# Output-projection tiles of the attention loop split into two half-contractions at separate steps, issued as four 32-column pieces, with the tail schedule re-spaced to suit

A Trainium2 kernel in raw Bass, reviewed for correctness before it was run.

## The reference

~~~python
import numpy as np
import jax
import jax.numpy as jnp
def _softmax(x, axis=-1):
    return jax.nn.softmax(x, axis=axis)
def _gelu(x):
    return jax.nn.gelu(x, approximate=True)
def _silu(x):
    return jax.nn.silu(x)
def _sigmoid(x):
    return jax.nn.sigmoid(x)
def _layernorm(x, axis=-1, eps=1e-05):
    m = jnp.mean(x, axis=axis, keepdims=True)
    v = jnp.var(x, axis=axis, keepdims=True)
    return (x - m) / jnp.sqrt(v + eps)
def _scatter_add(tgt, idx, src, axis=0):
    return tgt.at[idx].add(src)
def _segment_sum(src, seg, n):
    return jax.ops.segment_sum(src, seg, n)
kernel_name = 'mk_seq_postln_d1_jaxref_r4_5e6651'
def setup_inputs(seed: int=0):
    np.random.seed(seed)
    _w = jnp.asarray
    def _L0_attn_setup():
        import math
        import jax, jax.numpy as jnp
        import numpy as np
        B, S, DIM, HEADS = (1, 512, 256, 16)
        HEAD_DIM = DIM // HEADS
        key = jax.random.key(seed)
        ks = jax.random.split(key, 6)
        scale = DIM ** (-0.5)
        x = jax.random.normal(ks[0], (B, S, DIM), jnp.float32)
        wq = jax.random.normal(ks[1], (DIM, DIM), jnp.float32) * scale
        wk = jax.random.normal(ks[2], (DIM, DIM), jnp.float32) * scale
        wv = jax.random.normal(ks[3], (DIM, DIM), jnp.float32) * scale
        wo = jax.random.normal(ks[4], (DIM, DIM), jnp.float32) * scale
        pope_bias = -jax.random.uniform(ks[5], (HEADS, HEAD_DIM), jnp.float32) * 3.0
        return {'x': x, 'wq': wq, 'wk': wk, 'wv': wv, 'wo': wo, 'pope_bias': pope_bias}
    _L0_attn_in = _L0_attn_setup()
    def _L0_ffn_setup():
        import math
        import jax, jax.numpy as jnp
        import numpy as np
        D_MODEL = 256
        D_HIDDEN = 1024
        N_EXPERTS = 8
        TOP_K = 2
        CAPACITY_FACTOR = 1.25
        key = jax.random.key(seed)
        ks = jax.random.split(key, 8)
        s = 0.02
        x = jax.random.normal(ks[0], (4, 512, D_MODEL), dtype=jnp.float32)
        router_w = jax.random.normal(ks[1], (D_MODEL, N_EXPERTS), dtype=jnp.float32) * s
        router_b = jnp.zeros((N_EXPERTS,), dtype=jnp.float32)
        w1 = jax.random.normal(ks[2], (N_EXPERTS, D_MODEL, D_HIDDEN), dtype=jnp.float32) * s
        b1 = jnp.zeros((N_EXPERTS, D_HIDDEN), dtype=jnp.float32)
        w2 = jax.random.normal(ks[3], (N_EXPERTS, D_HIDDEN, D_MODEL), dtype=jnp.float32) * s
        b2 = jnp.zeros((N_EXPERTS, D_MODEL), dtype=jnp.float32)
        return {'x': x, 'router_w': router_w, 'router_b': router_b, 'w1': w1, 'b1': b1, 'w2': w2, 'b2': b2}
    _L0_ffn_in = _L0_ffn_setup()
    _d = {'L0_attn_x': _L0_attn_in['x'], 'L0_attn_wq': _L0_attn_in['wq'], 'L0_attn_wk': _L0_attn_in['wk'], 'L0_attn_wv': _L0_attn_in['wv'], 'L0_attn_wo': _L0_attn_in['wo'], 'L0_attn_pope_bias': _L0_attn_in['pope_bias'], 'L0_ffn_router_w': _L0_ffn_in['router_w'], 'L0_ffn_router_b': _L0_ffn_in['router_b'], 'L0_ffn_w1': _L0_ffn_in['w1'], 'L0_ffn_b1': _L0_ffn_in['b1'], 'L0_ffn_w2': _L0_ffn_in['w2'], 'L0_ffn_b2': _L0_ffn_in['b2']}
    _x0 = _d['L0_attn_x']
    _d['L0_attn_x'] = jax.random.normal(jax.random.fold_in(jax.random.key(seed), 1), (4, 1024, 256), dtype=_x0.dtype)
    del _x0
    return _d
def reference(L0_attn_x, L0_attn_wq, L0_attn_wk, L0_attn_wv, L0_attn_wo, L0_attn_pope_bias, L0_ffn_router_w, L0_ffn_router_b, L0_ffn_w1, L0_ffn_b1, L0_ffn_w2, L0_ffn_b2):
    def _L0_attn_ref(x, wq, wk, wv, wo, pope_bias):
        import math
        import jax, jax.numpy as jnp
        import numpy as np
        B, S, DIM, HEADS = (1, 512, 256, 16)
        HEAD_DIM = DIM // HEADS
        B_, S_, C = x.shape
        H = HEADS
        D = C // H
        q = jnp.einsum('bsc,oc->bso', x, wq).reshape(B_, S_, H, D).transpose(0, 2, 1, 3)
        k = jnp.einsum('bsc,oc->bso', x, wk).reshape(B_, S_, H, D).transpose(0, 2, 1, 3)
        v = jnp.einsum('bsc,oc->bso', x, wv).reshape(B_, S_, H, D).transpose(0, 2, 1, 3)
        inv_freqs = 10000.0 ** (-(jnp.arange(D, dtype=jnp.float32) / D))
        pos = jnp.arange(S_, dtype=jnp.float32)
        freqs = pos[:, None] * inv_freqs[None, :]
        bias = jnp.clip(pope_bias, -2.0 * math.pi, 0.0)
        freqs_with_bias = freqs[None, :, :] + bias[:, None, :]
        q_mag = jax.nn.softplus(q)
        k_mag = jax.nn.softplus(k)
        qp = freqs[None, None, :, :]
        kp = freqs_with_bias[None, :, :, :]
        q_embed = jnp.stack([q_mag * jnp.cos(qp), q_mag * jnp.sin(qp)], axis=-1).reshape(B_, H, S_, 2 * D)
        k_embed = jnp.stack([k_mag * jnp.cos(kp), k_mag * jnp.sin(kp)], axis=-1).reshape(B_, H, S_, 2 * D)
        scores = jnp.einsum('bhsd,bhtd->bhst', q_embed, k_embed) / D ** 0.5
        attn = jax.nn.softmax(scores, axis=-1)
        out = jnp.einsum('bhst,bhtd->bhsd', attn, v)
        out = out.transpose(0, 2, 1, 3).reshape(B_, S_, C)
        return jnp.einsum('bsc,oc->bso', out, wo)
    def _L0_ffn_ref(x, router_w, router_b, w1, b1, w2, b2):
        import math
        import jax, jax.numpy as jnp
        import numpy as np
        D_MODEL = 256
        D_HIDDEN = 1024
        N_EXPERTS = 8
        TOP_K = 2
        CAPACITY_FACTOR = 1.25
        B, T, D = x.shape
        N = B * T
        E = N_EXPERTS
        capacity = max(1, math.ceil(N / E * CAPACITY_FACTOR))
        x_flat = x.reshape(N, D)
        logits = x_flat.astype(jnp.float32) @ router_w + router_b
        gates = jax.nn.softmax(logits, axis=-1)
        _, topk_idx = jax.lax.top_k(gates, TOP_K)
        expert_mask = jax.nn.one_hot(topk_idx, E, dtype=jnp.int32).sum(1)
        pos = jnp.cumsum(expert_mask, axis=0) - 1
        expert_mask = expert_mask * (pos < capacity)
        valid = expert_mask > 0
        pos_c = jnp.where(valid, pos, capacity)
        e_idx = jnp.broadcast_to(jnp.arange(E), (N, E))
        dispatched = x_flat[:, None, :] * valid[:, :, None].astype(x.dtype)
        buf = jnp.zeros((E, capacity + 1, D), x.dtype).at[e_idx.ravel(), pos_c.ravel()].add(dispatched.reshape(N * E, D))
        buf = buf[:, :capacity]
        h = jax.nn.gelu(jnp.einsum('ecd,edh->ech', buf, w1) + b1[:, None, :], approximate=False)
        out = jnp.einsum('ech,ehd->ecd', h, w2) + b2[:, None, :]
        pos_g = jnp.minimum(pos_c, capacity - 1)
        gathered = out[e_idx, pos_g]
        weights = (gates * valid).astype(x.dtype)
        y = jnp.einsum('ned,ne->nd', gathered, weights)
        return y.reshape(B, T, D)
    x = L0_attn_x
    x = _layernorm(x + _L0_attn_ref(x, L0_attn_wq, L0_attn_wk, L0_attn_wv, L0_attn_wo, L0_attn_pope_bias), axis=-1)
    x = _layernorm(x + _L0_ffn_ref(x, L0_ffn_router_w, L0_ffn_router_b, L0_ffn_w1, L0_ffn_b1, L0_ffn_w2, L0_ffn_b2), axis=-1)
    return x
_drawn_inputs = setup_inputs
def setup_inputs(seed=0):
    import zlib
    import numpy as np
    out = dict(_drawn_inputs(seed))
    spreads = {'L0_ffn_router_b': (0.0, 0.473), 'L0_ffn_b1': (0.0, 0.8), 'L0_ffn_b2': (0.0, 0.4)}
    factors = {}
    for name, (base, spread) in spreads.items():
        noise = np.random.default_rng([zlib.crc32(name.encode()), seed]).standard_normal(out[name].shape)
        drawn = base * np.exp(spread * noise) if base else spread * noise
        out[name] = jnp.asarray(drawn.astype(out[name].dtype))
    for name, factor in factors.items():
        out[name] = (out[name] * factor).astype(out[name].dtype)
    return out
~~~

## The kernel before

This version passed the check below.

Parts that the change does not touch are left out, as marked.

~~~python
from contextlib import ExitStack
import concourse.bass as bass
from concourse import mybir
F32 = mybir.dt.float32
F32R = mybir.dt.float32r
BF16 = mybir.dt.bfloat16
I32 = mybir.dt.int32
ALU = mybir.AluOpType
ACT = mybir.ActivationFunctionType
AX = mybir.AxisListType
P = 128
BATCH, SEQ, DIM, HEADS = 4, 1024, 256, 16
HD = DIM // HEADS
EXPERTS, HIDDEN = 8, 1024
TOKENS = BATCH * SEQ
CAP = -(-TOKENS * 5 // (EXPERTS * 4))
SLOTS = EXPERTS * CAP
EPS = 1e-5
PI = 3.1415927410125732
KC = DIM // P
TB = SEQ // P
GH = 4
GROUPS = HEADS // GH
HALF = SEQ // 2
STEPS = 2 * TB
NG = BATCH * GROUPS
NSTEP = NG * STEPS
ROWS = 2 * HD
TERMS = ((0, 0), (0, 1), (1, 0))
BOUND = 60.0
ST = CAP // P
HK = HIDDEN // P
CH = CAP // 2
GATES = DIM
TOKEN = DIM + EXPERTS
WIDE = TOKEN + 1
OOB = 2 * SLOTS
def misc_schedule():
    at = {}
    def put(s, job):
        at.setdefault(s, []).append(job)
    for i in range(4):
        put(-10 + i, ("qk", 0, i))
# ... lines 44 to 46 left out
    put(-5, ("norms", 0))
    put(-3, ("count", 0))
    put(21, ("norms", 1))
    put(24, ("count", 1))
    put(66, ("fold", 0))
    for b in range(BATCH - 1):
        s0 = STEPS * GROUPS * b
        for i in range(4):
            put(s0 + (22, 30, 38, 46)[i], ("qk", 2 * b + 2, i))
            put(s0 + (54, 62, 70, 78)[i], ("qk", 2 * b + 3, i))
        for i in range(TB):
            put(s0 + ((41, 42, 43, 44, 45, 49, 50, 52) if b else (36, 37, 41, 42, 43, 45, 49, 50))[i], ("v", b + 1, i))
        for c, s in ((2 * b + 2, s0 + 56), (2 * b + 3, s0 + 84)):
            put(s, ("norms", c))
            put(s + 3, ("count", c))
    for u, (b, t0, t1) in enumerate(UNITS):
        s0, t = STEPS * GROUPS * (b + 1), TAIL[u]
        for n, s in enumerate(t.get("tile", ())):
            put(s0 + s, ("tile", u, t0 + n))
        put(s0 + t["place"], ("place", u))
    return at
def softplus_steps(at):
    hosts = {4: 5, 5: 9, 6: 13, 7: 17}
    for b in range(BATCH - 1):
        s0 = STEPS * GROUPS * b
        for i in range(4):
            hosts[8 * b + 8 + i] = s0 + (30, 38, 46, 49)[i]
            hosts[8 * b + 12 + i] = s0 + (62, 70, 75, 79)[i]
    return hosts
UNITS = [(b, 0, TB) for b in range(BATCH - 1)] + [(BATCH - 1, 0, TB // 2), (BATCH - 1, TB // 2, TB)]
ORDER = [(blk // 2, blk % 2) for blk in range(2 * NG - 4)] + [(NG - 2, 0), (NG - 1, 0), (NG - 2, 1), (NG - 1, 1)]
LOOP = dict(tile=(10, 11, 12, 13, 15, 18, 19, 21), rstd=22, norm=24, exp=27, pairs=(25, 26, 29, 33), top=28,
            place=34)
TAIL = [LOOP] * (BATCH - 1) + [
    dict(tile=(-10, -9, -7, -6), rstd=-4, norm=-4, pairs=(-4, -3), exp=-3, top=-3, place=0),
    dict(place=1)]
def build(nc, x_d, xT_d, wq_d, wk_d, wv_d, wo_d, bias_d, wr_d, br_d, w1_d, b1_d, w2_d, b2_d,
          trig_d, ident_d, tri_d, blocks_d, rev_d, base_d, blank_d, number_d, wop_d, woz_d, tile_d, out):
    jobs = misc_schedule()
    soft_at = softplus_steps(jobs)
    first, last = min(jobs), NSTEP + TAIL[-1]["place"] + 1
    number, n = {}, 0
    for s in range(first, last + 1):
        for job in jobs.get(s, ()):
            number[job] = n
            n += 1
    split_d = nc.dram_tensor("split_scratch", (2, BATCH, 2, HEADS, 2 * HD, SEQ), F32).ap()
    disp_d = nc.dram_tensor("dispatched", (SLOTS, WIDE), F32).ap()
    sum_d = nc.dram_tensor("sum_scratch", (TOKENS + CAP, DIM), F32).ap()
    with ExitStack() as both:
        sb2 = lambda name, shape, dt=F32: both.enter_context(nc.sbuf_tensor(name, shape, dt))
        ident = sb2("ident", [P, P])
        area_k = sb2("area_k", [P, KC * 2 * SEQ])
        area_q = sb2("area_q", [P, 2, 2, SEQ], F32R)
        area_s = sb2("area_s", [P, 2 * 2 * 2 * HALF], F32R)
        areas = (area_k, area_q, area_s)
        attention(nc, jobs, soft_at, number, first, last, x_d, xT_d, wq_d, wk_d, wv_d, wo_d, bias_d, wr_d,
                  br_d, trig_d, ident_d, tri_d, blocks_d, rev_d, base_d, blank_d, number_d, wop_d, woz_d, w1_d,
                  w2_d, split_d, disp_d, sum_d, ident, areas, out)
        experts(nc, w1_d, b1_d, w2_d, b2_d, tile_d, disp_d, sum_d, ident, areas, out)
def weight_views(areas):
    area_k, area_q, area_s = areas
    raw1 = area_k[:, 0:KC * HIDDEN].rearrange("p (k n) -> p k n", k=KC)
    raw2 = area_k[:, KC * HIDDEN:].rearrange("p (k n) -> p k n", k=HK)
    w1s = area_s[:].rearrange("p (s k n) -> p s k n", s=2, k=KC)
    w2s = area_q[:].rearrange("p s a n -> p s (a n)").rearrange("p s (k n) -> p s k n", k=HK)
    return raw1, raw2, w1s, w2s
def attention(nc, jobs, soft_at, number, first, last, x_d, xT_d, wq_d, wk_d, wv_d, wo_d, bias_d, wr_d, br_d,
              trig_d, ident_d, tri_d, blocks_d, rev_d, base_d, blank_d, number_d, wop_d, woz_d, w1_d, w2_d,
              split_d, disp_d, sum_d, ident, areas, out):
    with ExitStack() as ctx:
        sb = lambda name, shape, dt=F32: ctx.enter_context(nc.sbuf_tensor(name, shape, dt))
        sem = lambda name: ctx.enter_context(nc.semaphore(name))
        area_k, area_q, area_s = areas
        qtrig = sb("qtrig", [P, 2, SEQ])[:]
        ktrig = area_k[:].rearrange("p (k t n) -> p k t n", k=KC, t=2)
        raw1, raw2, w1s, w2s = weight_views(areas)
        wqks = [sb(f"wqk_{n}", [P, 2, KC, DIM], F32R) for n in ("hi", "lo")]
        wvs = [sb(f"wv_{n}", [P, KC, TOKEN], F32R) for n in ("hi", "lo")]
        woT = sb("woT", [P, KC, TOKEN])
        woz = sb("woz", [P, TOKEN])
        wr = sb("wr", [P, KC, EXPERTS])
        br = sb("br", [P, EXPERTS])
        tri = sb("tri", [P, P], BF16)
        ones = sb("ones", [P, P], BF16)
        blocks = sb("blocks", [P, P], BF16)
        square = sb("square", [P, 4, HALF], BF16)
        rev = sb("rev", [P, TB, EXPERTS])
        slot_base = sb("slot_base", [P, TB, EXPERTS])
# ... lines 136 to 143 left out
        tops = sb("tops", [P, 1])
        pairs = sb("pairs", [1, P])
        flags = sb("flags", [1, NG // 2], I32)
        stacks = [area_q[:], sb("stacks1", [P, 2, 2, SEQ], F32R)[:]]
        qst, kst = [[stack[:, qk] for stack in stacks] for qk in range(2)]
# ... lines 149 to 151 left out
        NPB, NSB = 4, 3
# ... lines 153 to 177 left out
        scatter_idx = sb("scatter_idx", [P, 2, TB], I32)
        gmax = sb("gmax", [P, 2 * GH * TB])
        gneg = sb("gneg", [P, GH * TB])
        grow = sb("grow", [GH * TB, P], F32R)
        spsum = [ctx.enter_context(nc.psum_tensor(f"spsum{i}", [P, 2, HALF], F32)) for i in range(NSB)]
        opsum = ctx.enter_context(nc.psum_tensor("opsum", [P, HALF], F32))
        misc = ctx.enter_context(nc.psum_tensor("misc", [P, HALF], F32))
# ... lines 185 to 200 left out
        s_full, s_free = sem("s_misc_full"), sem("s_misc_free")
        s_abs, s_soft = sem("s_abs"), sem("s_soft")
        s_split = sem("s_split")
        s_direct = [sem(f"s_direct{i}") for i in range(4)]
        s_first = [sem(f"s_first{i}") for i in range(4)]
        s_store = [sem(f"s_store{i}") for i in range(4)]
        s_square, s_top, s_flag = sem("s_square"), sem("s_top"), sem("s_flag")
        s_fill = [sem(f"s_fill{i}") for i in range(2)]
        s_score, s_exp, s_pv = sem("s_score"), sem("s_exp"), sem("s_pv")
        s_ofree, s_norm, s_aT, s_last = sem("s_ofree"), sem("s_onorm"), sem("s_aT"), sem("s_last_tile")
        s_scaled, s_cross = sem("s_scaled"), [sem(f"s_cross{n}") for n in range(2)]
        s_var, s_rstd, s_x1 = sem("s_var"), sem("s_rstd"), sem("s_x1")
        s_logit, s_gexp, s_mask, s_idx = sem("s_logit"), sem("s_gexp"), sem("s_mask"), sem("s_idx")
        s_scat, s_x1d, s_x1l = sem("s_scat"), sem("s_x1d"), sem("s_x1d_last")
        s_again, s_plain = sem("s_again"), sem("s_plain")
        s_scaled_pair, s_base_last = sem("s_scaled_pair"), sem("s_base_last")
        s_base = [sem(f"s_base{i}") for i in range(2)]
        last_plain = qtrig.rearrange("p k n -> p (k n)").rearrange("p (t d) -> p t d", t=TB)
        g_full, g_free, g_row = sem("s_gen_full"), sem("s_gen_free"), sem("s_gen_row")
        GEN = 2 * GH * TB
        NCONST = 8
        SPLIT_X = (14, 22)
        block = ctx.enter_context(nc.Block(no_gpsimd_drain=True))
        early = sum(len(jobs.get(s, ())) for s in range(first, 0))
        late = sum(len(jobs.get(s, ())) for s in range(first, NSTEP + 1))
        banks = [misc, *(b[:, n, :] for b in spsum for n in range(2))]
        def bank(job):
            n = number[job]
            if n < early:
                kind, _, i = (*job, 0)[:3]
                if (kind, i) == ("v", TB - 1):
                    return opsum
                return banks[{"qk": i, "v": (4, 5, 6, 0, 1, 4, 5)[i % 7], "norms": 2, "count": 3}[kind]]
            return banks[(n - late) % len(banks)] if n >= late else misc
        def last_bank(t):
            n = t - TB // 2
            return spsum[(2, 0)[n // 2]][:, n % 2, :]
        def jobs_at(s):
            return jobs.get(s, ())
        def raw_of(u):
            return (oden, onorm)[u - 2] if u in (2, 3) else raws[u % 2]
        def soft_of(u):
            return prob[u - 2][:, 0:HALF] if u in (2, 3) else softs[u % 2]
        def split_of(u):
            return aTs[u - 2].rearrange("p k n -> p (k n)").bitcast(F32R).rearrange(
                "p (s t n) -> p s t n", s=2, t=2) if u in (2, 3) else split[u % 2]
        def x_parts(b):
            return aTs[b % 2][:].bitcast(F32R), x_lo
        def softplus_at(s):
            return [u for u in sorted(soft_at) if soft_at[u] == s]
        def splits_at(s):
            return softplus_at(s - 1)
        def sums_at(s, part):
            if s in [NSTEP - n * TB + (1, 1, 2)[part] for n in (1, 2)]:
                return s // TB - 1
            s -= (2, 3, 5)[part]
            return s // TB - 1 if TB <= s < NSTEP - 2 * TB and s % TB == 0 else None
        rows_ready = [0]
        for u, (_, t0, t1) in enumerate(UNITS):
            rows_ready.append(rows_ready[-1] + ((t1 - t0) // 2 if "pairs" in TAIL[u] else 1))
        def pairs_at(s):
            return [(u, i) for u, (b, t0, t1) in enumerate(UNITS) for i in range((t1 - t0) // 2)
                    if "pairs" in TAIL[u] and s == STEPS * GROUPS * (b + 1) + TAIL[u]["pairs"][i]]
        def tail_at(s, what):
            for u, (b, _, _) in enumerate(UNITS):
                if s == STEPS * GROUPS * (b + 1) + TAIL[u].get(what, TB * NSTEP):
                    return u
# ... lines 268 to 300 left out
        def _(sp):
            sp.dma_start(ang[:, 0, :], bias_d).then_inc(s_bias, 16)
            sp.dma_start(wqk[:, 0], wq_d).then_inc(s_wqk[0], 16)
            sp.dma_start(xT[:, :, 0:HALF], xT_d[0][:, :, 0:HALF]).then_inc(s_xfirst[0], 16)
            sp.dma_start(wqk[:, 1], wk_d).then_inc(s_wqk[1], 16)
            sp.dma_start(qtrig[:, :, 0:HALF], trig_d[:, :, 0:HALF]).then_inc(s_trig[0], 16)
            sp.dma_start(wr[:], wr_d).then_inc(s_wr, 16)
            sp.dma_start(xT[:, :, HALF:], xT_d[0][:, :, HALF:]).then_inc(s_xfirst[1], 16)
            sp.dma_start(qtrig[:, :, HALF:], trig_d[:, :, HALF:]).then_inc(s_trig[1], 16)
            sp.dma_start(wv[:, :, 0:DIM], wv_d).then_inc(s_wv, 16)
            sp.dma_start(tri_f[:], tri_d).then_inc(s_const, 16)
            sp.dma_start(blocks_f[:], blocks_d).then_inc(s_const, 16)
            sp.dma_start(ident[:], ident_d).then_inc(s_const, 16)
            sp.dma_start(woT[:, :, 0:DIM], wo_d).then_inc(s_const, 16)
            sp.dma_start(br[:], br_d.to_broadcast((P, EXPERTS))).then_inc(s_const, 16)
            sp.dma_start(blank, blank_d).then_inc(s_blank, 16)
            sp.dma_start(rev[:].rearrange("p t e -> p (t e)"), rev_d).then_inc(s_const, 16)
# ... lines 318 to 323 left out
            def fill_direct(i):
                qk, cols = i % 2, slice(HALF * (i // 2), HALF * (i // 2 + 1))
                for part, ready in ((0, s_hi), (1, s_split)):
                    sp.wait_ge(ready, i + 1)
                    for t in range(2):
                        sp.dma_start(stacks[0][t:P:2, qk, part, cols].bitcast(F32),
                                     split_of(i)[0:GH * HD, part, t].bitcast(F32)).then_inc(s_direct[i], 16)
            def fill(grp):
                b, h0, par = grp // GROUPS, GH * (grp % GROUPS), grp % 2
                for i in range(4):
                    stored(sp, grp // 2, i)
                if grp >= 2:
                    sp.wait_ge(s_score, 2 * STEPS * (grp - 1))
                for qk in range(2):
                    for part in range(2):
# ... lines 339 to 342 left out
            def fill_crossed():
                grp, par = NG - 1, (NG - 1) % 2
                b, h0 = grp // GROUPS, GH * (grp % GROUPS)
                for i in range(4):
                    stored(sp, grp // 2, i)
                sp.wait_ge(s_score, 2 * STEPS * (grp - 1))
                for n in range(2):
                    cols = slice(HALF * n, HALF * (n + 1))
# ... lines 351 to 366 left out
            def gather_heads(blk):
# ... lines 368 to 370 left out
                if b and blk % (2 * GROUPS) < 2:
                    sp.wait_ge(s_full, number["qk", 2 * b + 1, 2 * qh + 1] + 1)
                for j in range(GH):
                    r = (g % 2) * GH * HD + HD * j
                    sp.dma_start(aTs[b % 2][r:r + HD, g // 2, HALF * qh:HALF * (qh + 1)],
                                 onorm[32 * j:32 * j + HD, :]).then_inc(s_aT, 16)
            for i in range(4):
                fill_direct(i)
            add_maxima(0)
            fill(1)
            for grp in range(NG):
# ... lines 382 to 391 left out
                if grp % GROUPS == 0 and b < BATCH - 1:
                    if b == 0:
                        sp.wait_ge(s_full, number["qk", KC - 1, 3] + 1)
                        sp.wait_ge(s_wparts, 2)
                    stored_plain(sp, b - 1)
                    sp.dma_start(x_half, xT_d[b + 1][:, :, 0:HALF]).then_inc(s_xhalf, 16)
                if grp == NG - 2:
                    stored_plain(sp, BATCH - 1)
                    sp.dma_start(x_half, xT_d[BATCH - 1][:, :, HALF:]).then_inc(s_xlast, 16)
                if grp == 1:
                    sp.dma_start(ress[0][:, :, 0:DIM], x_d[0]).then_inc(s_res, 16)
                if grp % GROUPS == 1 and b:
                    if b == 1:
                        sp.wait_ge(s_full, number["fold", 0] + 1)
                        sp.wait_ge(s_zero, 32)
                        sp.wait_ge(s_wparts, 1)
                    if b >= 2:
                        sp.wait_ge(s_scat, 16 * 2 * TB * (b - 1))
                        sp.wait_ge(s_x1d, 16 * (b - 1))
                    sp.dma_start(ress[b % 2][:, :, 0:DIM], x_d[b]).then_inc(s_res, 16)
                if grp == NG - 1:
                    sp.wait_ge(s_hi, NG * 2)
                    sp.dma_start(raw1, w1_d[0].rearrange("(k p) n -> p k n", p=P)).then_inc(s_w0, 16)
                    sp.dma_start(raw2, w2_d[0].rearrange("(k p) n -> p k n", p=P)).then_inc(s_w0, 16)
                gather_heads(2 * grp)
                if grp % GROUPS == 0 and b < BATCH - 1:
                    sp.wait_ge(s_xparts, 2 * b + 1)
                    sp.dma_start(x_half, xT_d[b + 1][:, :, HALF:]).then_inc(s_xhalf, 16)
            for u in range(len(UNITS)):
                if UNITS[u][0] == BATCH - 1:
# ... lines 422 to 427 left out
        def _(pool):
# ... lines 429 to 444 left out
            def split_rest(c, i):
                u = 4 * c + i
                raw = raws[u % 2]
                pool.wait_ge(s_raw, u + 1)
                pool.wait_ge(s_full, number["norms", c - 1] + 1)
                pool.tensor_tensor(square[:, i], raw[:], raw[:], ALU.mult).then_inc(s_square, 1)
                pool.wait_ge(s_hi, u + 1)
# ... lines 452 to 466 left out
            def split_x(b, half):
# ... lines 468 to 471 left out
                else:
                    pool.wait_ge(s_full, number["qk", 2 * b - 1, 2 * half + 1] + 1)
                    pool.wait_ge(s_full, number["tile", b - 2, TB // 2 * (half + 1) - 1] + 1)
                pool.wait_ge(s_xhalf, 16 * (n + 1))
                pool.tensor_copy(high, x_half).then_inc(s_xhigh, 1)
# ... lines 477 to 515 left out
            def normalise(blk):
                if blk:
                    pool.wait_ge(s_aT, 16 * GH * blk)
                pool.wait_ge(s_sums, 2 * blk + 2)
                pool.tensor_tensor(onorm[:], oraw[:], oden[:], ALU.mult).then_inc(s_norm, 1)
# ... lines 521 to 553 left out
        def _(act):
# ... lines 555 to 562 left out
            def softplus(u):
                soft = soft_of(u)
                if u < 4:
                    act.wait_ge(s_full, number["qk", 0, u] + 1)
                    chained(act.activation(soft[:], bank(("qk", 0, u))[:], ACT.Abs))
                else:
# ... lines 569 to 574 left out
            def first_values(i):
                act.wait_ge(s_full, number["v", 0, i] + 1)
                act.wait_ge(s_clear, 1)
                src = bank(("v", 0, i))
# ... lines 579 to 610 left out
            for s in range(last + 1):
# ... lines 612 to 620 left out
                if s == NSTEP:
                    weight_halves()
                if (u := tail_at(s, "rstd")) is not None:
                    rstd_guess(u)
                if (u := tail_at(s, "exp")) is not None:
                    gates_exp(u)
            u = len(UNITS) - 1
# ... lines 628 to 635 left out
            act.wait_ge(s_x1, rows_ready[-1])
            act.wait_ge(s_full, number["tile", BATCH - 2, TB - 1] + 1)
            for t in range(TB):
                ins = act.mul(last_plain[:, t, :], ress[(BATCH - 1) % 2][:, t, 0:DIM], again[:, BATCH - 1, t:t + 1])
            ins.then_inc(s_plain, 1)
        @block.tensor
        def _(pe):
            def begin(job):
                n, kind, i = number[job], job[0], job[-1]
                if n >= late:
                    pe.wait_ge(s_free, max(n - len(banks) + 1, late))
                elif n >= early:
                    pe.wait_ge(s_free, n)
                elif kind == "v" and i in (5, 6):
                    pe.wait_ge(s_vcopy, i - 4)
                elif kind == "v" and i >= 3:
                    pe.wait_ge(s_free, min(i - 2, 3))
                elif kind in ("norms", "count"):
                    pe.wait_ge(s_free, 3 if kind == "norms" else 4)
            def x_loaded(b, half):
                if b:
                    pe.wait_ge(s_wparts, 2)
                    pe.wait_ge(s_xparts, 2 * (b - 1) + half + 1)
                else:
                    pe.wait_ge(s_xfirst[half], 16)
            def run(job):
                kind, c, i = (*job, 0)[:3]
                misc = bank(job)
                begin(job)
                if kind == "qk":
                    ct, qk, half = c % KC, i % 2, i // 2
                    pe.wait_ge(s_wqk[qk], 16)
                    x_loaded(c // KC, half)
                    for k in range(KC if c >= KC else 0):
                        for n, (a, b) in enumerate(TERMS):
                            ins = pe.matmul(misc[:], wqks[a][:, qk, k, P * ct:P * (ct + 1)],
                                            x_parts(c // KC)[b][:, k, HALF * half:HALF * (half + 1)],
                                            start=k == 0 and n == 0, stop=k == KC - 1 and n == 2)
                    for k in range(KC if c < KC else 0):
                        ins = pe.matmul(misc[:], wqk[:, qk, k, P * ct:P * (ct + 1)],
                                        xT[:, k, HALF * half:HALF * (half + 1)],
                                        start=k == 0, stop=k == KC - 1)
                elif kind == "v":
                    pe.wait_ge(s_wv, 16)
                    pe.wait_ge(s_centred, 1)
                    x_loaded(c, i // (TB // 2))
                    for k in range(KC if c else 0):
                        for n, (a, b) in enumerate(TERMS):
                            ins = pe.matmul(misc[:, 0:TOKEN], x_parts(c)[a][:, k, P * i:P * (i + 1)],
                                            wvs[b][:, k, :], start=k == 0 and n == 0,
                                            stop=k == KC - 1 and n == 2)
                    for k in range(0 if c else KC):
                        ins = pe.matmul(misc[:, 0:TOKEN], xT[:, k, P * i:P * (i + 1)], wv[:, k, :],
                                        start=k == 0, stop=k == KC - 1)
                elif kind == "norms":
                    pe.wait_ge(s_setup, 1)
                    pe.wait_ge(s_square, 4 * c + 4)
                    for j in range(4):
                        ins = pe.matmul(misc[32 * j:32 * (j + 1), :], blocks[:, 0:P:4], square[:, j],
                                        start=True, stop=True)
                elif kind == "count":
                    pe.wait_ge(s_top, c + 1)
                    ins = pe.matmul(misc[0:1, 0:P], tops[:], ident[:], start=True, stop=True)
                elif kind == "fold":
                    pe.wait_ge(s_wop, 32)
                    pe.wait_ge(s_wparts, 1)
                    for k in range(KC + 1):
                        for d in range(KC):
                            for part in range(2):
                                ins = pe.matmul(misc[:, EXPERTS * k:EXPERTS * (k + 1)], wop[:, d, P * k:P * (k + 1)],
                                                wvs[part][:, d, DIM:].bitcast(F32), start=d == 0 and part == 0,
                                                stop=d == KC - 1 and part == 1)
                elif kind == "tile":
                    b = UNITS[c][0]
                    pe.wait_ge(s_aT, 16 * GH * (2 * GROUPS * (b + 1) if b < BATCH - 1 else 2 * NG - 2))
                    for k in range(KC):
                        ins = pe.matmul(misc[:, 0:TOKEN], aTs[b % 2][:, k, P * i:P * (i + 1)], woT[:, k, :],
                                        start=k == 0, stop=k == KC - 1)
                elif kind == "place":
                    pe.wait_ge(s_mask, c + 1)
                    _, t0, t1 = UNITS[c]
                    pos = misc[:, 0:(t1 - t0) * EXPERTS].rearrange("p (t e) -> p t e", e=EXPERTS)
                    pe.matmul(pos, tri[:], mask[:, t0:t1], start=True, stop=False)
                    for t in range(t0, t1 - 1):
                        pe.matmul(pos[:, t - t0 + 1:, :], ones[:],
                                  mask[:, t:t + 1, :].to_broadcast((P, t1 - 1 - t, EXPERTS)),
                                  start=False, stop=False)
                    ins = pe.matmul(pos, ones[:],
                                    before[:].unsqueeze(1).to_broadcast((P, t1 - t0, EXPERTS)),
                                    start=False, stop=True)
                ins.then_inc(s_full, 1)
            def group(grp, shifted):
                s0 = STEPS * grp
                groups = (grp,) if grp < NG - 2 else (grp, grp + 1)
                if shifted:
                    if grp:
                        values(s0 - 1)
                    for g in groups:
                        row_maxima(g, s0)
                else:
                    for g in groups:
                        pe.sem_inc(g_full, GEN + 1)
                if grp == 0 and not shifted:
                    idle_products(pe, banks[3][:, 0:P], ident, 3)
                    pe.wait_ge(s_direct[0], 64)
                    pe.wait_ge(s_direct[1], 64)
                    pe.wait_ge(s_vcopy, TB)
                for s in range(s0, s0 + STEPS * len(groups)):
                    if s == TB // 2 and not shifted:
                        filled(pe, 0)
                    if s == NSTEP - 3 * TB and not shifted:
                        pe.wait_ge(s_cross[0], 64)
                    if s == NSTEP - 3 * TB + TB // 2 and not shifted:
                        pe.wait_ge(s_cross[1], 64)
                    scores(s, shifted)
                    for job in jobs_at(s):
                        run(job)
                    if s > s0 or s and not shifted:
                        values(s - 1)
            branched = {}
            def choose(grp):
                pe.wait_ge(s_flag, grp // 2 + 1)
                flag = pe.value_load(flags[0:1, grp // 2:grp // 2 + 1], min_val=0, max_val=P)
                branched[grp] = nc.cur_bb
                pe.br_cond(flag > 0, f"shifted{grp}", f"plain{grp}")
                with nc.body(f"plain{grp}", valid_engines=[pe.engine]):
                    group(grp, False)
                    pe.br(f"joined{grp}")
                nc.switch_bb(f"joined{grp}")
            def aside(grp):
                with nc.body(f"shifted{grp}", parent=branched[grp], valid_engines=[pe.engine]):
                    group(grp, True)
                    pe.br(f"joined{grp}")
            def row_maxima(grp, s0):
                par = grp % 2
                pe.wait_ge(s_free, sum(len(jobs_at(i)) for i in range(first, s0)))
                filled(pe, grp)
                base = (GEN + 2) * grp
                for j in range(GH):
                    rows = slice(ROWS * j, ROWS * (j + 1))
                    for t in range(TB):
                        for half in range(2):
                            m = (j * TB + t) * 2 + half
                            if base + m:
                                pe.wait_ge(g_free, base + m)
                            for i, (a, b) in enumerate(TERMS):
                                ins = pe.matmul(misc[:], qst[par][rows, a, P * t:P * (t + 1)],
                                                kst[par][rows, b, HALF * half:HALF * (half + 1)],
                                                start=i == 0, stop=i == 2)
                            ins.then_inc(g_full, 1)
                pe.wait_ge(g_free, base + GEN + 1)
                pe.transpose(misc[0:GH * TB, 0:P], gneg[:], ident[:]).then_inc(g_full, 1)
                pe.wait_ge(g_row, 16 * GH * (grp + 1))
                pe.wait_ge(s_krow, 1)
            def scores(s, shifted):
                (grp, qh), kt = ORDER[s // TB], s % TB
                par = grp % 2
                cols = slice(HALF * qh, HALF * (qh + 1))
                for i, (a, b) in enumerate(TERMS):
                    for j in range(GH):
                        rows, u = slice(ROWS * j, ROWS * (j + 1)), 2 * s + j // 2
# ... lines 797 to 803 left out
                if shifted:
                    for j in range(GH):
# ... lines 806 to 808 left out
                        if j % 2 == 1:
                            ins.then_inc(s_score, 1)
            def values(s):
                (grp, _), kt = ORDER[s // TB], s % TB
                b, h0 = grp // GROUPS, GH * (grp % GROUPS)
                if s % (STEPS * GROUPS) == 0:
                    pe.wait_ge(s_free, number["v", b, TB - 1] + 1)
                pe.wait_ge(s_exp, 2 * s + 2)
                if kt == 0 and s >= TB:
# ... lines 818 to 823 left out
            def last_tokens(t):
                tok = slice(P * t, P * (t + 1))
                pe.wait_ge(s_aT, 16 * GH * (2 * NG - 4))
                pe.wait_ge(s_xlast, 16)
                pe.matmul(last_bank(t)[:, 0:TOKEN], aTs[1][:, 0, tok], woT[:, 0, :], start=True, stop=False)
# ... lines 829 to 831 left out
            def last_heads(t):
                if t > TB // 2:
                    last_tokens(t)
                pe.wait_ge(s_aT, 16 * GH * (2 * NG - 1))
                tok = slice(P * t, P * (t + 1))
                pe.matmul(last_bank(t)[:, 0:TOKEN], aTs[1][0:P // 2, 1, tok], woT[0:P // 2, 1, :],
                          start=False, stop=False)
            def last_group(t):
                n = t - TB // 2
                pe.wait_ge(s_norm, 2 * NG + n // 2)
                pe.matmul(last_bank(t)[:, 0:TOKEN], onorm[:, P * n:P * (n + 1)], woz[:], start=False, stop=True
                          ).then_inc(s_last, 1)
# ... lines 844 to 884 left out
        def _(dve):
# ... lines 886 to 973 left out
            def round_high(u):
# ... lines 975 to 977 left out
                tell(dve.tensor_copy(split[u % 2][:, 0], embs[u % 2][:]), s_hi)
            def read_out(job):
                kind, c, i = (*job, 0)[:3]
                misc = bank(job)
                if kind == "place":
                    gates(c)
                dve.wait_ge(s_full, number[job] + 1)
                if kind == "qk":
                    u = 4 * c + i
# ... lines 987 to 1040 left out
            def last_outputs():
# ... lines 1042 to 1044 left out
                link(dve.stream_shuffle(oden[:], opsum[:], [HD] * 32))
                dve.wait_ge(s_aT, 16 * GH * blk)
                for half in range(2):
                    cols = slice(HALF // 2 * half, HALF // 2 * (half + 1))
                    link(dve.reciprocal(oden[:, cols], oden[:, cols]))
                    tell(dve.tensor_tensor(onorm[:, cols], opsum[:, cols], oden[:, cols], ALU.mult), s_norm)
            def last_unit():
                u = len(UNITS) - 1
                b, t0, t1 = UNITS[u]
                T = slice(t0, t1)
# ... lines 1055 to 1066 left out
                top_two(u)
            def norm(u):
                b, t0, t1 = UNITS[u]
                link(dve.tensor_copy(ress[b % 2][:, t0:t1, TOKEN],
# ... lines 1071 to 1137 left out
            def general_maxima(grp):
                dve.wait_ge(s_flag, grp // 2 + 1)
                flag = dve.value_load(flags[0:1, grp // 2:grp // 2 + 1], min_val=0, max_val=P)
                with dve.If(flag > 0):
                    full, free = (GEN + 1) * grp, (GEN + 2) * grp
                    for m in range(GEN):
                        dve.wait_ge(g_full, full + m + 1)
                        dve.tensor_reduce(gmax[:, m:m + 1], misc[:], AX.X, ALU.max).then_inc(g_free, 1)
                    dve.wait_ge(g_free, free + GEN)
                    dve.tensor_reduce(gneg[:], gmax[:].rearrange("p (m h) -> p m h", h=2), AX.X, ALU.max,
                                      negate=True).then_inc(g_free, 1)
                    dve.wait_ge(g_full, full + GEN + 1)
                    dve.tensor_copy(grow[:], misc[0:GH * TB, 0:P]).then_inc(g_free, 1)
                    dve.wait_ge(g_free, free + GEN + 2)
                with dve.Else():
# ... lines 1153 to 1182 left out
            second_scale(BATCH - 1)
def idle_products(pe, bank, square, count):
    for _ in range(count):
        pe.matmul(bank, square[:], square[:], start=True, stop=True)
# ... lines 1187 to 1191 left out
def experts(nc, w1_d, b1_d, w2_d, b2_d, tile_d, disp_d, sum_d, ident, areas, out):
    with ExitStack() as ctx:
        sb = lambda name, shape, dt=F32: ctx.enter_context(nc.sbuf_tensor(name, shape, dt))
        sem = lambda name: ctx.enter_context(nc.semaphore(name))
# ... lines 1196 to 1208 left out
        NH = 3
# ... lines 1210 to 1218 left out
        LAST = EXPERTS - 1
        hp = [ctx.enter_context(nc.psum_tensor(f"hp{i}", [P, 2, HALF], F32)) for i in range(2)]
        yp = [ctx.enter_context(nc.psum_tensor(f"yp{i}", [P, HALF], F32)) for i in range(2)]
        tp = [ctx.enter_context(nc.psum_tensor(f"tp{i}", [P, HALF], F32)) for i in range(2)]
# ... lines 1223 to 1313 left out
        def _(pe):
            def turn(e, t):
# ... lines 1316 to 1325 left out
                ins.then_inc(s_turn, 1)
            def high_part(e, t, first, end):
                n = ST * e + t
                if first == 0 and n >= 2:
                    pe.wait_ge(s_z, n - 1)
                for m in range(first, end):
                    if t == 0:
                        pe.wait_ge(s_hhi, HK * e + m + 1)
                    pe.matmul(yp[n % 2][:].rearrange("p (s d) -> p s d", s=2),
                              hids[:, 0, m, P * t:P * (t + 1)], w2s[e % 2][:, :, m, :],
                              start=m == 0, stop=False)
            def low_part(e, t, first, end):
                n = ST * e + t
                for m in range(first, end):
# ... lines 1340 to 1563 left out
def kernel(L0_attn_x, L0_attn_wq, L0_attn_wk, L0_attn_wv, L0_attn_wo, L0_attn_pope_bias,
# ... lines 1565 to 1580 left out
    arrays = {
# ... lines 1582 to 1594 left out
        "trig": np.ascontiguousarray(np.tile(trig, (P // HD, 1, 1))),
# ... lines 1596 to 1598 left out
        "rev": np.tile(EXPERTS - e, (P, TB)).astype(np.float32),
        "base": np.tile(e * CAP - 1, (P, TB)).astype(np.float32),
# ... lines 1601 to 1604 left out
        "tile": np.tile(P * np.arange(ST, dtype=np.float32), (P, 1)),
    }
    nc = bacc.Bacc("TRN2", target_bir_lowering=False, num_devices=1)
    args = [nc.dram_tensor(f"in_{n}", a.shape, mybir.dt.from_np(a.dtype), kind="ExternalInput").ap()
            for n, a in arrays.items()]
    out = nc.dram_tensor("out", (BATCH, SEQ, DIM), F32, kind="ExternalOutput").ap()
# ... lines 1611 to 1614 left out
~~~

## The change

Each token tile of the output projection inside the attention loop used to run as one burst of two full-width matmuls in a single step. The new version opens a tile at one step with the first half of the contraction and closes it at the next step with the second half, so that less TensorE work lands between two score steps. Each half is issued as four matmuls of 32 tokens, each writing its own 32-partition strip of the PSUM bank. The schedules of the tail work and of `SPLIT_X` move later to match.

~~~diff
--- before.py
+++ after.py
@@ -64,8 +64,15 @@
         for n, s in enumerate(t.get("tile", ())):
             put(s0 + s, ("tile", u, t0 + n))
         put(s0 + t["place"], ("place", u))
     return at
+def opened_early():
+    at = {}
+    for u, (b, t0, _) in enumerate(UNITS):
+        t = TAIL[u]
+        for n, s in enumerate(t.get("open", ())):
+            at[STEPS * GROUPS * (b + 1) + s] = ("tile", u, t0 + n)
+    return at
 def softplus_steps(at):
     hosts = {4: 5, 5: 9, 6: 13, 7: 17}
     for b in range(BATCH - 1):
         s0 = STEPS * GROUPS * b
@@ -74,16 +81,19 @@
             hosts[8 * b + 12 + i] = s0 + (62, 70, 75, 79)[i]
     return hosts
 UNITS = [(b, 0, TB) for b in range(BATCH - 1)] + [(BATCH - 1, 0, TB // 2), (BATCH - 1, TB // 2, TB)]
 ORDER = [(blk // 2, blk % 2) for blk in range(2 * NG - 4)] + [(NG - 2, 0), (NG - 1, 0), (NG - 2, 1), (NG - 1, 1)]
-LOOP = dict(tile=(10, 11, 12, 13, 15, 18, 19, 21), rstd=22, norm=24, exp=27, pairs=(25, 26, 29, 33), top=28,
-            place=34)
-TAIL = [LOOP] * (BATCH - 1) + [
+LOOP = dict(open=(10, 12, 14, 16, 18, 20, 23, 25), tile=(11, 13, 15, 17, 19, 21, 24, 26), rstd=27, norm=28, exp=31,
+            pairs=(29, 32, 33, 34), top=33, place=36)
+TAIL = [LOOP] * (BATCH - 2) + [
+    dict(open=(10, 12, 14, 16, 18, 20, 22, 24), tile=(11, 13, 15, 17, 19, 21, 23, 25), rstd=26, norm=27, exp=29,
+         pairs=(28, 30, 31, 32), top=30, place=34),
     dict(tile=(-10, -9, -7, -6), rstd=-4, norm=-4, pairs=(-4, -3), exp=-3, top=-3, place=0),
     dict(place=1)]
 def build(nc, x_d, xT_d, wq_d, wk_d, wv_d, wo_d, bias_d, wr_d, br_d, w1_d, b1_d, w2_d, b2_d,
           trig_d, ident_d, tri_d, blocks_d, rev_d, base_d, blank_d, number_d, wop_d, woz_d, tile_d, out):
     jobs = misc_schedule()
+    opened = opened_early()
     soft_at = softplus_steps(jobs)
     first, last = min(jobs), NSTEP + TAIL[-1]["place"] + 1
     number, n = {}, 0
     for s in range(first, last + 1):
@@ -99,9 +109,9 @@
         area_k = sb2("area_k", [P, KC * 2 * SEQ])
         area_q = sb2("area_q", [P, 2, 2, SEQ], F32R)
         area_s = sb2("area_s", [P, 2 * 2 * 2 * HALF], F32R)
         areas = (area_k, area_q, area_s)
-        attention(nc, jobs, soft_at, number, first, last, x_d, xT_d, wq_d, wk_d, wv_d, wo_d, bias_d, wr_d,
+        attention(nc, jobs, opened, soft_at, number, first, last, x_d, xT_d, wq_d, wk_d, wv_d, wo_d, bias_d, wr_d,
                   br_d, trig_d, ident_d, tri_d, blocks_d, rev_d, base_d, blank_d, number_d, wop_d, woz_d, w1_d,
                   w2_d, split_d, disp_d, sum_d, ident, areas, out)
         experts(nc, w1_d, b1_d, w2_d, b2_d, tile_d, disp_d, sum_d, ident, areas, out)
 def weight_views(areas):
@@ -110,9 +120,9 @@
     raw2 = area_k[:, KC * HIDDEN:].rearrange("p (k n) -> p k n", k=HK)
     w1s = area_s[:].rearrange("p (s k n) -> p s k n", s=2, k=KC)
     w2s = area_q[:].rearrange("p s a n -> p s (a n)").rearrange("p s (k n) -> p s k n", k=HK)
     return raw1, raw2, w1s, w2s
-def attention(nc, jobs, soft_at, number, first, last, x_d, xT_d, wq_d, wk_d, wv_d, wo_d, bias_d, wr_d, br_d,
+def attention(nc, jobs, opened, soft_at, number, first, last, x_d, xT_d, wq_d, wk_d, wv_d, wo_d, bias_d, wr_d, br_d,
               trig_d, ident_d, tri_d, blocks_d, rev_d, base_d, blank_d, number_d, wop_d, woz_d, w1_d, w2_d,
               split_d, disp_d, sum_d, ident, areas, out):
     with ExitStack() as ctx:
         sb = lambda name, shape, dt=F32: ctx.enter_context(nc.sbuf_tensor(name, shape, dt))
@@ -218,9 +228,9 @@
         last_plain = qtrig.rearrange("p k n -> p (k n)").rearrange("p (t d) -> p t d", t=TB)
         g_full, g_free, g_row = sem("s_gen_full"), sem("s_gen_free"), sem("s_gen_row")
         GEN = 2 * GH * TB
         NCONST = 8
-        SPLIT_X = (14, 22)
+        SPLIT_X = (18, 27)
         block = ctx.enter_context(nc.Block(no_gpsimd_drain=True))
         early = sum(len(jobs.get(s, ())) for s in range(first, 0))
         late = sum(len(jobs.get(s, ())) for s in range(first, NSTEP + 1))
         banks = [misc, *(b[:, n, :] for b in spsum for n in range(2))]
@@ -657,12 +667,24 @@
                     pe.wait_ge(s_wparts, 2)
                     pe.wait_ge(s_xparts, 2 * (b - 1) + half + 1)
                 else:
                     pe.wait_ge(s_xfirst[half], 16)
+            def tile_part(job, k):
+                _, u, i = job
+                b = UNITS[u][0]
+                if k == 0:
+                    begin(job)
+                    pe.wait_ge(s_aT, 16 * GH * (2 * GROUPS * (b + 1) if b < BATCH - 1 else 2 * NG - 2))
+                for j in range(GH):
+                    tok = P * i + 32 * j
+                    ins = pe.matmul(bank(job)[32 * j:32 * (j + 1), 0:TOKEN], aTs[b % 2][:, k, tok:tok + 32],
+                                    woT[:, k, :], start=k == 0, stop=k == KC - 1)
+                return ins
             def run(job):
                 kind, c, i = (*job, 0)[:3]
                 misc = bank(job)
-                begin(job)
+                if kind != "tile":
+                    begin(job)
                 if kind == "qk":
                     ct, qk, half = c % KC, i % 2, i // 2
                     pe.wait_ge(s_wqk[qk], 16)
                     x_loaded(c // KC, half)
@@ -705,13 +727,10 @@
                                 ins = pe.matmul(misc[:, EXPERTS * k:EXPERTS * (k + 1)], wop[:, d, P * k:P * (k + 1)],
                                                 wvs[part][:, d, DIM:].bitcast(F32), start=d == 0 and part == 0,
                                                 stop=d == KC - 1 and part == 1)
                 elif kind == "tile":
-                    b = UNITS[c][0]
-                    pe.wait_ge(s_aT, 16 * GH * (2 * GROUPS * (b + 1) if b < BATCH - 1 else 2 * NG - 2))
-                    for k in range(KC):
-                        ins = pe.matmul(misc[:, 0:TOKEN], aTs[b % 2][:, k, P * i:P * (i + 1)], woT[:, k, :],
-                                        start=k == 0, stop=k == KC - 1)
+                    for k in range(1 if job in opened.values() else 0, KC):
+                        ins = tile_part(job, k)
                 elif kind == "place":
                     pe.wait_ge(s_mask, c + 1)
                     _, t0, t1 = UNITS[c]
                     pos = misc[:, 0:(t1 - t0) * EXPERTS].rearrange("p (t e) -> p t e", e=EXPERTS)
@@ -747,8 +766,10 @@
                         pe.wait_ge(s_cross[0], 64)
                     if s == NSTEP - 3 * TB + TB // 2 and not shifted:
                         pe.wait_ge(s_cross[1], 64)
                     scores(s, shifted)
+                    if s in opened:
+                        tile_part(opened[s], 0)
                     for job in jobs_at(s):
                         run(job)
                     if s > s0 or s and not shifted:
                         values(s - 1)
~~~

## The check

The check is the build for the chip, then a run in the instruction-level simulator with its race detector on. The run must end, and the outputs must be finite and agree with the reference within bounds. The ways it can end:

A. it passes
B. a data race: two accesses to the same memory (SBUF, PSUM or DRAM) that nothing orders, a PSUM bank conflict among them
C. a semaphore race: a wait that different increments can meet, or an increment or clear that is not ordered with a wait and can change what the wait sees
D. deadlock or hang: instructions wait on each other for ever, whether the build finds the cycle, the simulator stops, or the run times out
E. NaN or inf turns up in an output or on the way
F. wrong values: finite, but they differ from the reference by more than the check allows
G. a read of memory that was never written or still holds another tile's data, or an access out of bounds
H. the build refuses the kernel: no space, an operand or instruction that the hardware rules do not allow, or a check of the builder such as low-precision accumulation
I. the chip stops the program with an error

## The review, before the run

**Bank `misc` and the `s_free` handshake (most risk).** Between `early` and `late`, every job uses the one bank `misc`. `begin` does `elif n >= early: pe.wait_ge(s_free, n)`, so job n starts only after jobs 0 to n-1 have all been read out. This is sound only if TensorE issues jobs in number order. Numbers follow the step of the "tile" entry, but an opened tile now calls `begin` at its "open" step. `group` places that call ahead of the step's own jobs:

`if s in opened: tile_part(opened[s], 0)`, then `for job in jobs_at(s): run(job)`.

No lower-numbered job may therefore sit at the open step, or ahead of the tile in the closing step's list.

The constants are TB = 8, STEPS = 16, GROUPS = 4, so a batch is 64 steps. Unit 0 has s0 = 64. Jobs of the b = 0 pass that spill past step 63 are:
- `("qk", 3, 2)` at 70 and `("qk", 3, 3)` at 78, which are relative 6 and 14;
- `("norms", 3)` at 84, relative 20;
- `("count", 3)` at 87, relative 23.

`LOOP["open"]` contains 14, 20 and 23. The old tile steps 10, 11, 12, 13, 15, 18, 19, 21 avoided all three.

Trace of unit 0:
- Step 74 opens tile 0 and step 75 closes it, with no job between. Safe.
- Steps 76 and 77 do the same for tile 1. Safe.
- Step 78 has `opened[78] = ("tile", 0, 2)`, which closes at 79, and `jobs_at(78)` holds `("qk", 3, 3)`. If the qk job has number N, the tile has N+1.
- `tile_part` runs first and waits for `s_free >= N+1`, which needs job N to have been read out.
- Job N is issued by TensorE after this wait. VectorE's `read_out` of job N sits on `dve.wait_ge(s_full, number[job] + 1)`. Neither side can move.

Both the plain and the shifted branch run this code, so the flag does not matter. The visible handshake gives one `s_free` increment per job. `row_maxima` waits for exactly the number of earlier jobs, and `values` waits for `number["v", b, TB - 1] + 1`. No spare increment would let the wait through.

Swapping the two statements would cure 14, 20 and 23 in `LOOP`. It would not cure unit 2, where tile 6 opens at 22 and closes at 23. `("count", 7)` is at 128 + 87 = 192 + 23 and is put in the list before the tile.

**Accumulation between open and close.** The Trainium skill's PSUM page makes `start` clear bits per bank and 32-partition quadrant. Four starts on four different quadrants do not disturb each other. The first two tiles have no foreign write between their halves.

**Completion.** Only the last matmul (k = 1, j = 3) carries `s_full`. Matmuls complete in order, so one increment covers all eight. The count per job is unchanged.

**aTs.** The `s_aT` wait moves with k = 0 and is unchanged in value. The pool's overwrite still waits for `number["tile", b - 2, ...] + 1` in `s_full`. `SPLIT_X = (18, 27)` follows the closes of tile 3 (17) and tile 7 (26).

**Unopened tiles of unit 3.** `range(1 if job in opened.values() else 0, KC)` starts at 0, and `begin` is called once at k = 0. Safe.

**Shapes and numerics.** The stationary slice is [128, 32], the moving operand [128, 264] and the output [32, 264]. 264 fp32 columns fit a bank. The 32-partition output form is already used by "norms", though in bf16. The sum per element keeps its two terms in the same order.

**Least trust:** the open call at step 78, ahead of `("qk", 3, 3)`.

A 3%, B 2%, C 1%, D 89%, E 0%, F 2%, G 0%, H 3%, I 0%.

Forecast: D.

## The result

The version deadlocked.

~~~text
DeadlockException: Deadlock detected!
simulate(): machine quiescent with 5 timeline(s) still parked — deadlock:
  core 0 I-2130: parked on SemWait { wait: SyncWait { sync_type: semaphore, id: 158, ant_name: Some("s_score"), wait_mode: sem_ge_imm, wait_value: Some(159), wait_reg: None }, receive_overhead_ns: 4 }
  core 0 I-21781: parked on SemWait { wait: SyncWait { sync_type: semaphore, id: 136, ant_name: Some("s_misc_full"), wait_mode: sem_ge_imm, wait_value: Some(41), wait_reg: None }, receive_overhead_ns: 11 }
  core 0 I-318: parked on SemWait { wait: SyncWait { sync_type: semaphore, id: 126, ant_name: Some("s_x_parts"), wait_mode: sem_ge_imm, wait_value: Some(3), wait_reg: None }, receive_overhead_ns: 0 }
  core 0 I-5220: parked on SemWait { wait: SyncWait { sync_type: semaphore, id: 137, ant_name: Some("s_misc_free"), wait_mode: sem_ge_imm, wait_value: Some(41), wait_reg: None }, receive_overhead_ns: 12 }
  core 0 I-938: parked on SemWait { wait: SyncWait { sync_type: semaphore, id: 117, ant_name: Some("s_raw"), wait_mode: sem_ge_imm, wait_value: Some(16), wait_reg: None }, receive_overhead_ns: 8 }
  Core 0: PE waits for DVE, DVE waits for PE.
  The program has branches, so an instruction said to be still to come may never run.
  Core 0: PE is stuck at I-5220 (EventSemaphore, just before kernel.py:679): s_misc_free (Sem137) is 40 and must be >= 41. DVE I-21782 (TensorCopy, kernel.py:1011) would add 1, but comes 1 instruction after I-21781, where DVE is stuck; 73 more instructions would add to it.
  Core 0: DVE is stuck at I-21781 (EventSemaphore, just before kernel.py:1011): s_misc_full (Sem136) is 40 and must be >= 41. PE I-3879 (Matmult, kernel.py:716) adds 1 on each pass of its loop, and PE is stuck in that loop at I-5220; 193 more instructions would add to it.
  Core 0: SP is stuck at I-318 (DMACopy, kernel.py:429): s_x_parts (Sem126) is 2 and must be >= 3. PL I-951 (TensorTensor, kernel.py:488) would add 1, but comes 8 instructions after I-938, where PL is stuck; 3 more instructions would add to it.
  Core 0: PL is stuck at I-938 (EventSemaphore, just before kernel.py:460): s_raw (Sem117) is 15 and must be >= 16. DVE I-21948 (TensorScalarPtr, kernel.py:984) would add 1, but comes 84 instructions after I-21781, where DVE is stuck; 16 more instructions would add to it.
  Core 0: ACT is stuck at I-2130 (EventSemaphore, just before kernel.py:627): s_score (Sem158) is 158 and must be >= 159. PE I-3774 (Matmult, kernel.py:820) adds 1 on each pass of its loop, and PE is stuck in that loop at I-5220; 991 more instructions would add to it.
~~~

## The repair

A later version passed the same check. Against the failing version:

~~~diff
--- before.py
+++ after.py
@@ -64,35 +64,36 @@
         for n, s in enumerate(t.get("tile", ())):
             put(s0 + s, ("tile", u, t0 + n))
         put(s0 + t["place"], ("place", u))
     return at
 def opened_early():
     at = {}
     for u, (b, t0, _) in enumerate(UNITS):
         t = TAIL[u]
         for n, s in enumerate(t.get("open", ())):
-            at[STEPS * GROUPS * (b + 1) + s] = ("tile", u, t0 + n)
+            if s < t["tile"][n]:
+                at[STEPS * GROUPS * (b + 1) + s] = ("tile", u, t0 + n)
     return at
 def softplus_steps(at):
     hosts = {4: 5, 5: 9, 6: 13, 7: 17}
     for b in range(BATCH - 1):
         s0 = STEPS * GROUPS * b
         for i in range(4):
             hosts[8 * b + 8 + i] = s0 + (30, 38, 46, 49)[i]
             hosts[8 * b + 12 + i] = s0 + (62, 70, 75, 79)[i]
     return hosts
 UNITS = [(b, 0, TB) for b in range(BATCH - 1)] + [(BATCH - 1, 0, TB // 2), (BATCH - 1, TB // 2, TB)]
 ORDER = [(blk // 2, blk % 2) for blk in range(2 * NG - 4)] + [(NG - 2, 0), (NG - 1, 0), (NG - 2, 1), (NG - 1, 1)]
-LOOP = dict(open=(10, 12, 14, 16, 18, 20, 23, 25), tile=(11, 13, 15, 17, 19, 21, 24, 26), rstd=27, norm=28, exp=31,
-            pairs=(29, 32, 33, 34), top=33, place=36)
+LOOP = dict(open=(10, 12, 15, 17, 19, 21, 24, 26), tile=(11, 13, 16, 18, 19, 21, 25, 27), rstd=28, norm=29, exp=31,
+            pairs=(29, 32, 33, 34), top=33, place=37)
 TAIL = [LOOP] * (BATCH - 2) + [
-    dict(open=(10, 12, 14, 16, 18, 20, 22, 24), tile=(11, 13, 15, 17, 19, 21, 23, 25), rstd=26, norm=27, exp=29,
-         pairs=(28, 30, 31, 32), top=30, place=34),
+    dict(open=(10, 12, 15, 17, 19, 21, 24, 26), tile=(11, 13, 16, 18, 19, 21, 25, 26), rstd=27, norm=28, exp=30,
+         pairs=(28, 29, 30, 31), top=31, place=34),
     dict(tile=(-10, -9, -7, -6), rstd=-4, norm=-4, pairs=(-4, -3), exp=-3, top=-3, place=0),
     dict(place=1)]
 def build(nc, x_d, xT_d, wq_d, wk_d, wv_d, wo_d, bias_d, wr_d, br_d, w1_d, b1_d, w2_d, b2_d,
           trig_d, ident_d, tri_d, blocks_d, rev_d, base_d, blank_d, number_d, wop_d, woz_d, tile_d, out):
     jobs = misc_schedule()
     opened = opened_early()
     soft_at = softplus_steps(jobs)
     first, last = min(jobs), NSTEP + TAIL[-1]["place"] + 1
     number, n = {}, 0
~~~

## Which parts matter

Each of these was run through the same check:

- only the part of the repair at lines 73 to 73 (from `at[STEPS * GROUPS * (b + 1) + s] = ("tile", u, t0 + n)`) of the failing version: deadlocked, as before
- only the part of the repair at lines 85 to 89 (from `LOOP = dict(open=(10, 12, 14, 16, 18, 20, 23, 25), tile=(11, 13, 15, 1`) of the failing version: passed the check

## Why

**The lines.** A job's number follows the step of its "tile" entry. `begin` turns that number into a wait: `elif n >= early: pe.wait_ge(s_free, n)`. This needs TensorE to issue jobs in number order. The change lets a tile call `begin` at its "open" step, ahead of that step's own jobs:

`if s in opened: tile_part(opened[s], 0)`, then `for job in jobs_at(s): run(job)`.

`LOOP` has `open=(10, 12, 14, ...)`. For unit 0, s0 is 64, so ("tile", 0, 2) opens at step 78 and closes at 79. The entry `(54, 62, 70, 78)[i]` puts ("qk", 3, 3) at step 78, so the qk job has the lower number.

**Order of events.**
- PE, in code order at step 78: the scores, the tile's wait on `s_free`, then the qk job, whose last matmul raises `s_full`.
- DVE, in code order: the wait on `s_full` for the qk job, then the copy that raises `s_free`.
- PE's wait needs DVE's increment. DVE's wait needs the qk job, which stands after PE's wait.

**The message.**
- PE waits for `s_misc_free` >= 41 just before line 679, the matmul of `tile_part`. `begin` waits for n, so the tile is job 41.
- DVE waits for `s_misc_full` >= 41, which is `number[job] + 1`, so it expects job 40.
- `s_score` is 158. At two increments per step, steps 0 to 78 have been scored, so PE stopped after the scores of step 78.
- Pool waits for `s_raw` >= 16. In `split_rest` that is u = 15, which is ("qk", 3, 3).
- ACT wants the first score of step 79. SP waits for `s_x_parts`, which Pool would raise. These three waits only follow from the pair.

**Later collisions.** Relative steps 20 and 23 carry ("norms", 2u + 3) and ("count", 2u + 3), and `LOOP` opens tiles at both. Unit 2's own row opens at 14 and 20, and opens at 22 across the count at 23. By the same reasoning each would stop PE, but no run reached them.

**The repair.** The timetable lines alone passed. They move the opens to 10, 12, 15, 17, 19, 21, 24 and 26, and close the tiles no later than one step on. No open, and no interval from open to close, now contains 14, 20 or 23. Issue order matches number order again, so this removes the cycle itself.

The guard `if s < t["tile"][n]:` alone deadlocked as before, because every open in the failing table precedes its close and the guard drops nothing. In the new table it drops only tiles that open and close in one step. The old code handles those too, one half directly after the other.

The 32-partition pieces have nothing to do with the fault and stay in the passing version. The runs do not separate the "open" and "tile" tuples from `rstd`, `norm`, `exp`, `pairs`, `top` and `place`, which sit on the same lines. Several of those move one step later, as the last tile does. Nothing in the code shown enforces the order rule after the repair.

**Not settled.** In the repaired table tile 2 opens at 15 and closes at 16, across a group boundary (steps 79 and 80 for unit 0). In the shifted branch `row_maxima` waits only for jobs before s0, which leaves this tile out, and then writes `misc` with `start=i == 0`. Read from the code, that would destroy the half-summed tile. No failing-version pair crossed this boundary. The later version passed the check, so its run likely did not meet this hazard.

## On a chip

Yes: a chip would hang in the same way, since the TensorE stream stops at a wait that only a later instruction of that stream can lead to satisfying. This rests on the code and on the Trainium skill's page "Debugging Trainium Hangs", which gives unsatisfiable semaphore waits as a usual cause of kernel hangs. No run on a chip is shown.

## The review in hindsight

The review forecast D and was right. The deciding step was to ask what `begin` assumes, that jobs are issued in number order, and then to list the jobs of the previous pass that spill into the unit's steps. That gave 6, 14, 20 and 23, and "Step 78 has `opened[78] = ("tile", 0, 2)`, which closes at 79, and `jobs_at(78)` holds `("qk", 3, 3)`."

The run confirms it closely. The review's N is 40: PE waits for 41 on `s_misc_free`, DVE waits for 41 on `s_misc_full`, and `s_score` at 158 marks step 78 as the last one scored.

It also saw that swapping the two statements would not help unit 2, where the tile is open from 22 to 23 across the count job. That agrees with the repair, which moved the steps and kept the statement order, although the swap was not run. No real flaw shows in the part that decided the forecast.

## What to carry to other kernels

When a change starts a piece of work earlier than the slot that gave it its number, find every wait computed from that number and check that issue order still equals number order. Lay the new early steps beside all other work on the same buffer, including jobs that an earlier loop pass spills into the range and writers outside the job list, and check both the shared step and the interval between open and close. A guard that drops no entry of the table in use cannot repair the table: here the guard alone deadlocked as before, and the moved steps alone passed.
